# A change to a kernel

A Trainium2 kernel in Tile. Each change is traced through the code before it is run; then its result is given, and at the end why.

## The reference

~~~python
import numpy as np
import jax
import jax.numpy as jnp
def _softmax(x, axis=-1):
    return jax.nn.softmax(x, axis=axis)
def _gelu(x):
    return jax.nn.gelu(x, approximate=True)
def _silu(x):
    return jax.nn.silu(x)
def _sigmoid(x):
    return jax.nn.sigmoid(x)
def _layernorm(x, axis=-1, eps=1e-05):
    m = jnp.mean(x, axis=axis, keepdims=True)
    v = jnp.var(x, axis=axis, keepdims=True)
    return (x - m) / jnp.sqrt(v + eps)
def _scatter_add(tgt, idx, src, axis=0):
    return tgt.at[idx].add(src)
def _segment_sum(src, seg, n):
    return jax.ops.segment_sum(src, seg, n)
kernel_name = 'mk_gnn_resnorm_d1_gnn_r8_2c994b'
def setup_inputs(seed: int=0):
    np.random.seed(seed)
    _w = jnp.asarray
    def _rec_inputs():
        import jax
        import jax.numpy as jnp
        _gk = jax.random.key(seed)
        x = -0.0005121 + 1.001 * jax.random.normal(jax.random.fold_in(_gk, 1), (6250, 64), jnp.float32)
        _s = jax.random.randint(jax.random.fold_in(_gk, 2), (100000,), 0, 6250, jnp.int32)
        _d = jax.random.randint(jax.random.fold_in(_gk, 3), (100000,), 0, 6250, jnp.int32)
        _loop = jnp.arange(6250, dtype=jnp.int32)
        src = jnp.concatenate([_s, _d, _loop])
        dst = jnp.concatenate([_d, _s, _loop])
        _o = jnp.argsort(dst, stable=True)
        src = src[_o]
        dst = dst[_o]
        edge_attr_64 = 0.000189758 + 1.00013 * jax.random.normal(jax.random.fold_in(_gk, 12), (206250, 64), jnp.float32)
        return (x, src, dst, edge_attr_64)
    x, src, dst, edge_attr_64 = _rec_inputs()
    def _L0_gnn_setup():
        import jax, jax.numpy as jnp
        import numpy as np
        N_NODES = 6250
        N_EDGES = 100000
        IN_NODE = 64
        IN_EDGE = 64
        HIDDEN = 128
        OUT_NODE = 64
        def _linear_params(key, fan_in, fan_out):
            k1, k2 = jax.random.split(key)
            bound = 1.0 / np.sqrt(fan_in)
            W = jax.random.uniform(k1, (fan_out, fan_in), jnp.float32, -bound, bound)
            b = jax.random.uniform(k2, (fan_out,), jnp.float32, -bound, bound)
            return (W, b)
        key = jax.random.key(seed)
        ks = jax.random.split(key, 10)
        src_node_features = jax.random.normal(ks[0], (N_NODES, IN_NODE), jnp.float32)
        edge_index = jax.random.randint(ks[1], (2, N_EDGES), 0, N_NODES, dtype=jnp.int32).astype(jnp.int64)
        edge_attr = jax.random.normal(ks[2], (N_EDGES, IN_EDGE), jnp.float32)
        u = jax.random.normal(ks[3], (1, 16), jnp.float32)
        batch = jnp.zeros((N_NODES,), jnp.int64)
        W1a, b1a = _linear_params(ks[4], IN_NODE + IN_EDGE, HIDDEN)
        W1b, b1b = _linear_params(ks[5], HIDDEN, OUT_NODE)
        W2a, b2a = _linear_params(ks[6], IN_NODE + OUT_NODE, HIDDEN)
        W2b, b2b = _linear_params(ks[7], HIDDEN, OUT_NODE)
        Wr, br = _linear_params(ks[8], OUT_NODE + IN_NODE, OUT_NODE)
        return {'src_node_features': src_node_features, 'edge_index': edge_index, 'edge_attr': edge_attr, 'u': u, 'batch': batch, 'W1a': W1a, 'b1a': b1a, 'W1b': W1b, 'b1b': b1b, 'W2a': W2a, 'b2a': b2a, 'W2b': W2b, 'b2b': b2b, 'Wr': Wr, 'br': br}
    _L0_gnn_all = _L0_gnn_setup()
    _L0_gnn_in = {k: v for k, v in _L0_gnn_all.items() if k in ('u', 'W1a', 'b1a', 'W1b', 'b1b', 'W2a', 'b2a', 'W2b', 'b2b', 'Wr', 'br')}
    del _L0_gnn_all
    return {'x': x, 'src': src, 'dst': dst, 'edge_attr_64': edge_attr_64, 'L0_gnn_u': _L0_gnn_in['u'], 'L0_gnn_W1a': _L0_gnn_in['W1a'], 'L0_gnn_b1a': _L0_gnn_in['b1a'], 'L0_gnn_W1b': _L0_gnn_in['W1b'], 'L0_gnn_b1b': _L0_gnn_in['b1b'], 'L0_gnn_W2a': _L0_gnn_in['W2a'], 'L0_gnn_b2a': _L0_gnn_in['b2a'], 'L0_gnn_W2b': _L0_gnn_in['W2b'], 'L0_gnn_b2b': _L0_gnn_in['b2b'], 'L0_gnn_Wr': _L0_gnn_in['Wr'], 'L0_gnn_br': _L0_gnn_in['br']}
def reference(x, src, dst, edge_attr_64, L0_gnn_u, L0_gnn_W1a, L0_gnn_b1a, L0_gnn_W1b, L0_gnn_b1b, L0_gnn_W2a, L0_gnn_b2a, L0_gnn_W2b, L0_gnn_b2b, L0_gnn_Wr, L0_gnn_br):
    import jax
    import jax.numpy as jnp
    def _L0_gnn_ref(src_node_features, edge_index, edge_attr, u, batch, W1a, b1a, W1b, b1b, W2a, b2a, W2b, b2b, Wr, br):
        import jax, jax.numpy as jnp
        import numpy as np
        N_NODES = 6250
        N_EDGES = 100000
        IN_NODE = 64
        IN_EDGE = 64
        HIDDEN = 128
        OUT_NODE = 64
        def _linear_params(key, fan_in, fan_out):
            k1, k2 = jax.random.split(key)
            bound = 1.0 / np.sqrt(fan_in)
            W = jax.random.uniform(k1, (fan_out, fan_in), jnp.float32, -bound, bound)
            b = jax.random.uniform(k2, (fan_out,), jnp.float32, -bound, bound)
            return (W, b)
        n_nodes = src_node_features.shape[0]
        row, col = (edge_index[0], edge_index[1])
        msg = jnp.concatenate([src_node_features[col], edge_attr], axis=1)
        h = jax.nn.relu(msg @ W1a.T + b1a)
        h = h @ W1b.T + b1b
        sums = jax.ops.segment_sum(h, row, num_segments=n_nodes)
        counts = jax.ops.segment_sum(jnp.ones((h.shape[0],), h.dtype), row, num_segments=n_nodes)
        agg = sums / jnp.maximum(counts, 1.0)[:, None]
        z = jnp.concatenate([src_node_features, agg], axis=1)
        z = jax.nn.relu(z @ W2a.T + b2a)
        z = z @ W2b.T + b2b
        out = jnp.concatenate([z, src_node_features], axis=1) @ Wr.T + br
        return out
    edge_index = jnp.stack([src, dst])
    batch0 = jnp.zeros((6250,), jnp.int32)
    x = _layernorm(x + _L0_gnn_ref(x, edge_index, edge_attr_64, L0_gnn_u, batch0, L0_gnn_W1a, L0_gnn_b1a, L0_gnn_W1b, L0_gnn_b1b, L0_gnn_W2a, L0_gnn_b2a, L0_gnn_W2b, L0_gnn_b2b, L0_gnn_Wr, L0_gnn_br), axis=-1)
    return x
_drawn_inputs = setup_inputs
def setup_inputs(seed=0):
    import zlib
    import numpy as np
    out = dict(_drawn_inputs(seed))
    spreads = {}
    factors = {'edge_attr_64': 8.0,
     'L0_gnn_W1a': 8.0,
     'L0_gnn_b1a': 30.821,
     'L0_gnn_W1b': 8.0,
     'L0_gnn_b1b': 58.172,
     'L0_gnn_b2a': 28.271,
     'L0_gnn_b2b': 11.011,
     'L0_gnn_br': 4.291}
    for name, (base, spread) in spreads.items():
        noise = np.random.default_rng([zlib.crc32(name.encode()), seed]).standard_normal(out[name].shape)
        drawn = base * np.exp(spread * noise) if base else spread * noise
        out[name] = jnp.asarray(drawn.astype(out[name].dtype))
    for name, factor in factors.items():
        out[name] = (out[name] * factor).astype(out[name].dtype)
    return out
~~~

## The kernel

This version passes the check below. Parts that the changes do not touch are left out, as marked.

~~~python
from contextlib import ExitStack
import concourse.bass as bass
import concourse.tile as tile
from concourse import mybir
from concourse._compat import with_exitstack
from concourse.masks import make_identity
F32 = mybir.dt.float32
BF16 = mybir.dt.bfloat16
I32 = mybir.dt.int32
U16 = mybir.dt.uint16
AF = mybir.ActivationFunctionType
ALU = mybir.AluOpType
# ... lines 13 to 39 left out
):
# ... lines 41 to 44 left out
    NT = E // P
# ... lines 46 to 69 left out
    before = const.tile([P, P], F32, name="before")
    nc.vector.tensor_scalar(before, diff_i, 0.0, None, op0=ALU.is_gt)
# ... lines 72 to 207 left out
    ):
# ... lines 209 to 232 left out
        def scatter(idx, data):
# ... lines 234 to 239 left out
            tc.declare_no_dep(s.ins, group="slots", reason="each slot is written once")
# ... lines 241 to 311 left out
                    nc.tensor.matmul(ps[:, r, :], oh[:, r, j, :], rt[:, r, j, : D + 1], start=True, stop=True)
                if was is None:
                    nc.vector.tensor_copy(acc[:, :, j, :], ps)
                else:
                    for r in range(RUNS):
                        t = r * RUN + t0 + j
                        nc.vector.scalar_tensor_tensor(
                            acc[:, r, j, :], was[:, r, :], keep[:, t : t + 1], ps[:, r, :],
                            op0=ALU.mult, op1=ALU.add,
                        )
                was = acc[:, :, j, :]
            nc.scalar.dma_start(sums_v[:, :, t0 : t0 + RED, :], acc)
        nc.vector.tensor_copy(ends_at, was)
    with (
        tc.tile_pool(name="node1", bufs=1) as n1,
        tc.tile_pool(name="nw", bufs=3) as nw,
        tc.tile_pool(name="nw_ps", bufs=2, space=PSUM) as nps,
    ):
        for b in range(NB):
            nc.gpsimd.indirect_dma_start(
                out=agg[:, b, :],
                out_offset=None,
                in_=sums,
                in_offset=bass.IndirectOffsetOnAxis(ap=lastidx[:, b : b + 1], axis=0),
            )
        for r in range(RUNS - 1):
            part = n1.tile([P, NB, D + 1], F32, name="part")
            nc.vector.tensor_tensor(
                part,
                ends_at[:, r : r + 1, :].to_broadcast([P, NB, D + 1]),
                cross[:, r, :, None].to_broadcast([P, NB, D + 1]),
                op=ALU.mult,
            )
            nc.vector.tensor_add(agg, agg, part)
        xb = n1.tile([P, NB, D], F32, name="xb")
        nc.vector.tensor_add(xb, zin[:, :, :D], br_t[:, None, :].to_broadcast([P, NB, D]))
        rc = n1.tile([P, NB], F32, name="rc")
        y = n1.tile([P, NB, D], F32, name="y")
        mv = n1.tile([P, NB, 2], F32, name="mv")
        for b0 in range(0, NB, SUB):
            n = min(SUB, NB - b0)
            bs = slice(b0, b0 + n)
            nc.vector.tensor_scalar(rc[:, bs], agg[:, bs, D], 1.0, None, op0=ALU.max)
            nc.vector.reciprocal(rc[:, bs], rc[:, bs])
            nc.vector.tensor_tensor(
                zin[:, bs, D:], agg[:, bs, :D], rc[:, bs, None].to_broadcast([P, n, D]), op=ALU.mult
            )
            tr = nps.tile([P, SUB * P], F32, name="ntr")
            for j in range(n):
                nc.tensor.transpose(tr[:, j * P : (j + 1) * P], zin[:, b0 + j, :], ident)
            zT = nw.tile([P, SUB * P], F32, name="zT")
            nc.vector.tensor_copy(zT[:, : n * P], tr[:, : n * P])
            p1 = nps.tile([P, SUB * P], F32, name="np1")
            nc.tensor.matmul(p1[:, : n * P], w2a_t, zT[:, : n * P], start=True, stop=True)
            z1 = nw.tile([P, SUB * P], F32, name="z1")
            nc.scalar.activation(z1[:, : n * P], p1[:, : n * P], AF.Relu, bias=b2a_t)
            p2 = nps.tile([D, SUB * P], F32, name="np2")
            nc.tensor.matmul(p2[:, : n * P], w2b_t, z1[:, : n * P], start=True, stop=True)
            z2 = nw.tile([D, SUB * P], F32, name="z2")
            nc.scalar.activation(z2[:, : n * P], p2[:, : n * P], AF.Identity, bias=b2b_t)
            p3 = nps.tile([P, SUB, D], F32, name="np3")
            for j in range(n):
                js = slice(j * P, (j + 1) * P)
                nc.tensor.matmul(p3[:, j, :], z2[:, js], wrz_t, start=True, stop=False)
                nc.tensor.matmul(p3[:, j, :], zT[:D, js], wrx_t, start=False, stop=True)
            nc.vector.tensor_add(y[:, bs, :], p3[:, :n, :], xb[:, bs, :])
            st = nw.tile([P, SUB, 6], F32, name="st")
            for j in range(n):
                nc.vector.bn_stats(st[:, j, :], y[:, b0 + j, :])
                nc.vector.bn_aggr(mv[:, b0 + j, :], st[:, j, :])
        rstd = n1.tile([P, NB], F32, name="rstd")
        nc.scalar.activation(rstd, mv[:, :, 1], AF.Sqrt, bias=eps)
        nc.vector.reciprocal(rstd, rstd)
        for b in range(NB):
            nc.vector.tensor_scalar(
                y[:, b, :], y[:, b, :], mv[:, b, 0:1], rstd[:, b : b + 1], op0=ALU.subtract, op1=ALU.mult
            )
        nc.sync.dma_start(out[: NF * P].rearrange("(b p) f -> p b f", p=P), y[:, :NF, :])
        nc.sync.dma_start(out[NF * P :], y[:REM, NF, :])
NG = 13
WIN = 64
STEP = 77
EPOCHS = (82, 17, 14, 7, 4)
NEAR = 8
Y_AHEAD = 32
HEAD = 117
FULL = (4, 8, 12, 16, 18)
BIG = 2.0**20
LATE = 4
BUFS = 3
RD = 6
# ... lines 403 to 409 stand in the diff
REST = 336
AT = (5, 12)
FAR = -1000.0
def order_of(ngr):
    return [i * STEP % ngr for i in range(ngr)]
@with_exitstack
def fast_path(
    ctx: ExitStack,
    tc: tile.TileContext,
    flag: bass.AP,
    xT: bass.AP,
    srcT: bass.AP,
    dst: bass.AP,
    first: bass.AP,
    edgeT: bass.AP,
    w1b: bass.AP,
    w2b: bass.AP,
    w1aT: bass.AP,
    b1a: bass.AP,
    w1bT: bass.AP,
    b1b: bass.AP,
    w2aT: bass.AP,
    b2a: bass.AP,
    w2bT: bass.AP,
    b2b: bass.AP,
    wrT: bass.AP,
    br: bass.AP,
    out: bass.AP,
):
    nc = tc.nc
    D, N = xT.shape
    H = w1aT.shape[1]
    NT = srcT.shape[1]
    E = NT * P
    NB = N // P + 1
    NGR = NT // NG
    REM = N - (NB - 1) * P
    NE = len(EPOCHS)
    W = H + 2
    BLK = NG
    HALF = -(-NB // 2)
    T = BLK + 1
    order = order_of(NGR)
    assert NT % NG == 0 and NGR == sum(EPOCHS) and HEAD % BLK == 0 and sorted(order) == list(range(NGR))
    class Epoch:
        pass
    class Step:
        def __init__(self, epoch, at, lo, hi):
            self.epoch, self.at, self.lo, self.hi = epoch, at, lo, hi
    def by_bin(of_bin, of_rest):
        return [of_bin] * (NB - 1) + [of_rest]
    def edges_of(b, n):
        nodes = min(N, (b + 1) * P) - b * P
        mean = n * BLK * P * nodes * (1 / N - 1 / E)
        return nodes, mean, SPREAD * mean**0.5
    def low_of(b, n):
        _, mean, dev = edges_of(b, n)
        return max(0, int(mean - dev)) // P
    epochs, at_blk = [], 0
    for e, n in enumerate(EPOCHS):
        ep_ = Epoch()
        ep_.first, ep_.end = at_blk, at_blk + n
        at_blk += n
        taken = order[ep_.first : ep_.end]
        def top_of(b):
            nodes, mean, dev = edges_of(b, n)
            own = [
                min((g + 1) * N / NGR, b * P + nodes) - max(g * N / NGR, b * P)
                for g in taken
            ]
            own = sum(v for v in own if v > 0)
            rest = E % N if b == NB - 1 and NGR - 1 in taken else 0
            return -(-int(mean + own + rest + dev + 2 * SPREAD) // P)
        ep_.cap = by_bin(max(top_of(b) for b in range(NB - 1)), top_of(NB - 1))
        ep_.low = by_bin(low_of(0, n), low_of(NB - 1, n))
        ep_.steps, lo = [], by_bin(0, 0)
        for t in FULL if e == 0 else ():
            at = next(k for k in range(n) if low_of(0, k) >= t)
            hi_ = by_bin(t, low_of(NB - 1, at))
            ep_.steps.append(Step(ep_, at, lo, hi_))
            lo = hi_
        assert all(a <= b for a, b in zip(lo, ep_.low))
        ep_.steps.append(Step(ep_, ep_.end, lo, ep_.cap))
        epochs.append(ep_)
    steps = [st for ep_ in epochs for st in ep_.steps]
    PADT = max(c - l for ep_ in epochs[:BUFS] for c, l in zip(ep_.cap, ep_.low))
    STRIDE = max(epochs[0].cap) * P
    for e, ep_ in enumerate(epochs[BUFS:]):
        assert all(a >= b for a, b in zip(epochs[e % BUFS].cap, ep_.cap))
    const = ctx.enter_context(tc.tile_pool(name="fconst", bufs=1))
    dram = ctx.enter_context(tc.tile_pool(name="fdram", bufs=1, space=DRAM))
    buffers = [dram.tile([NB * STRIDE, W], F32, name=f"rows{i}") for i in range(BUFS)]
    for e, ep_ in enumerate(epochs):
        ep_.rows = buffers[e % BUFS]
    relt = dram.tile([NGR, NG * P], BF16, name="relt")
    ytab = dram.tile([NB * P, H], F32, name="ytab")
    by_edge = ctx.enter_context(ExitStack())
    ep = by_edge.enter_context(tc.tile_pool(name="fedge", bufs=1))
    base_i = const.tile([1, NGR], I32, name="base_i")
    nc.sync.dma_start(base_i, first.rearrange("(o g) -> o g", o=1))
    rt_all = ep.tile([P, READS, RD * W], F32, name="rt")
    rts = [rt_all[:, i, :].rearrange("p (t f) -> p t f", f=W) for i in range(READS)]
    def lent(i, n):
        return rt_all.rearrange("p i f -> p (i f)")[:, i : i + n]
    src_i = lent(0, NT).bitcast(I32)
    nc.sync.dma_start(src_i[:, :HEAD], srcT[:, :HEAD])
    near_i = const.tile([P, NEAR], I32, name="near_i")
    nc.sync.dma_start(near_i[D:, :], first[:NEAR].rearrange("(o g) -> o g", o=1).to_broadcast([WIN, NEAR]))
    def load(ap, name):
        t = const.tile(list(ap.shape), F32, name=name)
        nc.sync.dma_start(t, ap)
        return t
    def column(ap, name):
        t = const.tile([ap.shape[0], 1], F32, name=name)
        nc.sync.dma_start(t, ap.rearrange("(p o) -> p o", o=1))
        return t
# ... lines 526 to 532 stand in the diff
    zT = const.tile([P, NB * P], F32, name="zT")
    near = lent(2 * NT + NG * P * 3 // 2, NEAR * WIN).rearrange("p (g w) -> p g w", w=WIN)
    nc.vector.memset(zT[:D, N:], 0.0)
    iota_i = const.tile([P, P], I32, name="iota_i")
    nc.gpsimd.iota(iota_i, pattern=[[1, P]], base=0, channel_multiplier=0)
    diff_i = const.tile([P, P], I32, name="diff_i")
    nc.gpsimd.iota(diff_i, pattern=[[1, P]], base=0, channel_multiplier=-1)
    eye_b = const.tile([P, P], F32, name="eye_b")
    nc.vector.tensor_scalar(eye_b, diff_i, 0.0, BIG, op0=ALU.is_equal, op1=ALU.mult)
    ones = const.tile([P, P], F32, name="ones")
    nc.vector.memset(ones, 1.0)
    part_i = const.tile([P, 1], I32, name="part_i")
    nc.gpsimd.iota(part_i, pattern=[[0, 1]], base=0, channel_multiplier=1)
    part_f = const.tile([P, 1], F32, name="part_f")
    nc.vector.tensor_copy(part_f, part_i)
    nc.gpsimd.memset(near[: D + 1], 1.0)
    for e, ep_ in enumerate(epochs):
        ep_.tot = const.tile([P, 2 * HALF], F32, name=f"tot{e}")
    win_i = const.tile([1, NGR], I32, name="win_i")
    nc.vector.tensor_scalar(win_i, base_i, float(N - WIN), None, op0=ALU.min)
    hi = ep.tile([P, NT], BF16, name="hi")
    lo = ep.tile([P, NT], BF16, name="lo")
    rowidx = ep.tile([P, NT], I32, name="rowidx")
    def bins(c0, c1):
        tmp_i = lent(NT, NT)[:, c0:c1].bitcast(I32)
        nc.vector.tensor_scalar(tmp_i, src_i[:, c0:c1], 7, None, op0=ALU.arith_shift_right)
        nc.vector.tensor_copy(hi[:, c0:c1], tmp_i)
        nc.vector.tensor_scalar(tmp_i, src_i[:, c0:c1], P - 1, None, op0=ALU.bitwise_and)
        nc.scalar.copy(lo[:, c0:c1], tmp_i)
    ident = const.tile([P, P], F32, name="ident")
    make_identity(nc, ident)
    padrow = const.tile([P, PADT * W], F32, name="padrow")
    nc.gpsimd.memset(padrow, 0.0)
    eps = const.tile([P, 1], F32, name="eps")
    nc.gpsimd.memset(eps, EPS)
    part = const.tile([P, NB, H + 1], F32, name="part")
    with (
        tc.tile_pool(name="orow", bufs=1) as op,
        tc.tile_pool(name="oh", bufs=3) as ohp,
        tc.tile_pool(name="node", bufs=4) as nodep,
        tc.tile_pool(name="cps", bufs=1, space=PSUM) as cpp,
        tc.tile_pool(name="slotp", bufs=1, space=PSUM) as slpp,
        tc.tile_pool(name="sps", bufs=2, space=PSUM) as spp,
        tc.tile_pool(name="hps", bufs=3, space=PSUM) as hp,
    ):
        by_slot = ctx.enter_context(ExitStack())
        rp = by_slot.enter_context(tc.tile_pool(name="rhs", bufs=1))
        slp = by_slot.enter_context(tc.tile_pool(name="slot", bufs=2))
        slp1 = by_slot.enter_context(tc.tile_pool(name="slot1", bufs=1))
        rest = const.tile([P, REST], F32, name="rest")
        orows = [op.tile([P, BLK, W], F32, name=f"orow{i}") for i in range(ROWS)]
        for r in orows:
            nc.gpsimd.memset(r[:, :, H], 1.0)
        rhss = [rp.tile([P, NG * P], F32, name=f"rhs{i}") for i in range(EDGES)]
        def edges(g):
            nc.sync.dma_start(rhss[g % EDGES][:D, :], edgeT[:, g * NG * P : (g + 1) * NG * P])
        dst_i = lent(2 * NT, NG * P)[:NGR].bitcast(I32)
        rel = lent(2 * NT + NG * P, NG * P // 2)[:NGR].bitcast(BF16)
        out_of = const.tile([P, 2], F32, name="out_of")
        nc.vector.memset(out_of, 0.0)
        at_i = const.tile([NGR, 1], I32, name="at_i")
        at_f = const.tile([NGR, 1], F32, name="at_f")
        def load_x():
            half = NB // 2 * P
            nc.sync.dma_start(
                zT[D : D + 1, :].rearrange("o (b p) -> o b p", p=P), ones[:1, None, :].to_broadcast([1, NB, P])
            )
            nc.sync.dma_start(zT[:D, :half], xT[:, :half])
            nc.sync.dma_start(zT[:D, half:N], xT[:, half:])
        def load_dst():
            nc.sync.dma_start(at_i, first.rearrange("(g o) -> g o", o=1))
            nc.sync.dma_start(dst_i, dst.rearrange("(g e) -> g e", e=NG * P))
        def places_in_windows():
            nc.vector.tensor_scalar(at_f, at_i, float(N - WIN), None, op0=ALU.min)
            nc.vector.tensor_scalar(rel, dst_i, at_f, None, op0=ALU.subtract)
            nc.sync.dma_start(relt, rel)
        yv = ytab.rearrange("(b p) h -> p b h", p=P)
        def y_rows(b_lo, b_hi):
            for b0 in range(b_lo, b_hi, SUB):
                n = min(SUB, b_hi - b0)
# ... lines 613 to 639 left out
        near_f = steady[:, P + 2 + HALF * T :][:, :NEAR]
# ... lines 641 to 752 left out
        def group(g):
            rhs = rhss[g % EDGES]
            if g < NEAR:
                all_of = dst[g * NG * P : (g + 1) * NG * P].rearrange("(o e) -> o e", o=1)
                s = nc.sync.dma_start(rhs[D:, :].bitcast(I32), all_of.to_broadcast([WIN, NG * P]))
                edges(g)
                w = nc.sync.value_load(win_i[0:1, g : g + 1], min_val=0, max_val=N - WIN)
                nc.sync.dma_start(near[:D, g, :], xT[:, bass.ds(w, WIN)])
                return rhs, None, mv[g % MV]
            edges(g)
            half = NG * P // 2
            rel = rhs[D:, :].bitcast(BF16).rearrange("p (h e) -> p h e", h=2)[:, :, half:]
            s = nc.sync.dma_start(
                rel, relt[g : g + 1, :].rearrange("o (h e) -> o h e", h=2).to_broadcast([WIN, 2, half])
            )
            w = nc.sync.value_load(win_i[0:1, g : g + 1], min_val=0, max_val=N - WIN)
            m = mv[g % MV]
            nc.sync.dma_start(m[D:, :], ytab[bass.ds(w, WIN), :])
            return rhs, rel, m
        def columns(g):
            rhs, rel, _ = made[g]
            if g < NEAR:
# ... lines 775 to 783 left out
        def window(g):
            ps = hp.tile([P, H], F32, name="h_ps")
            nc.tensor.matmul(ps[D:, :], near[: D + 1, g, :], w1x_t, start=True, stop=True)
            nc.scalar.copy(mv[g % MV][D:, :], ps[D:, :])
        made = {}
        def hidden(k, parts):
            orow = orows[k % ROWS]
            rhs, _, m = made[k]
# ... lines 792 to 797 left out
        def scatter(ep_, k):
            e, orow = epochs.index(ep_), orows[k % ROWS]
            for j in range(BLK):
# ... lines 801 to 807 left out
                tc.declare_no_dep(s.ins, group=f"slots{e}", reason="each slot is written once")
# ... lines 809 to 813 left out
                for i, st in enumerate(ep_.steps[:-1]):
                    if st.at <= k:
                        tc.declare_no_dep(s.ins, group=f"reads{i}", reason="later edges have later slots")
                if k < EARLY:
                    tc.declare_no_dep(s.ins, group="cleared", reason="no edge has these slots yet")
# ... lines 819 to 826 left out
        def clear(e, i):
# ... lines 828 to 831 left out
            for b0, b1 in parts:
# ... lines 833 to 839 left out
                if e == 0:
                    tc.declare_no_dep(s.ins, group="slots0", reason="no edge has these slots yet")
                    tc.add_to_no_dep_group("cleared", s.ins)
                    cleared.append(s.ins)
        def read(k, st, b0, nb, t0, n):
            rt = rts[state["rt"] % READS][:, : nb * n, :]
# ... lines 846 to 850 left out
            if st is not st.epoch.steps[-1]:
                for j in range(st.at, k + 1):
                    tc.declare_no_dep(s.ins, group=f"block{j}", reason="later edges have later slots")
# ... lines 854 to 900 left out
                b += nb
            return res
        def groups_of(st):
            res, bins_, tiles = [], 0, 0
            for b, nb, t0, n in reads_of(st):
                c = nb * (st.hi[b] - st.lo[b])
                if t0 == st.lo[b]:
                    if not res or bins_ + nb > SUMS or tiles + c > TILES:
                        res.append([])
                        bins_, tiles = 0, 0
                    bins_, tiles = bins_ + nb, tiles + c
                res[-1].append((b, nb, t0, n))
            return res
        class Sums:
            def __init__(self, k, st, reads):
                self.st, self.reads = st, [(*r, read(k, st, *r)) for r in reads]
                self.b0 = reads[0][0]
                self.nb = reads[-1][0] + reads[-1][1] - self.b0
        issued, marked, totals = [], [], []
        def mark():
            if issued:
                g = issued.pop(0)
                g.oh = nodes_of(g.st, g.reads)
                marked.append(g)
        def collect(n):
            while len(totals) > n:
                g = totals.pop(0)
                to = part[:, g.b0 : g.b0 + g.nb, :]
                if g.st is steps[0]:
                    nc.scalar.copy(to, g.ps[:, : g.nb, :])
                else:
                    nc.vector.tensor_add(to, to, g.ps[:, : g.nb, :])
        def sum_next():
            if not marked:
                mark()
            g = marked.pop(0)
            g.ps = spp.tile([P, SUMS, H + 1], F32, name="sum_ps")
            summed(g.st, g.reads, g.oh, lambda b: g.ps[:, b - g.b0, :])
            totals.append(g)
            mark()
            collect(1)
            return g
        epoch_of = [ep_ for ep_ in epochs for _ in range(ep_.end - ep_.first)]
        groups_at = [[] for _ in range(NGR + LATE)]
        for st, after in zip(steps, steps[1:]):
            grs = groups_of(st)
            n = after.at - st.at
            for i in range(n):
                groups_at[st.at + LATE + i] = [(st, g) for g in grs[i * len(grs) // n : (i + 1) * len(grs) // n]]
        to_issue = []
        def issue(k):
            while to_issue and sum(len(g.reads) for g in issued + marked) + len(to_issue[0][1]) <= READS:
                issued.append(Sums(k, *to_issue.pop(0)))
        clears = {5 + 2 * i: (0, i) for i in range(CLEAR)}
        for e in range(1, BUFS):
            clears.update({8 * e + 2 + 2 * i: (e, i) for i in range(CLEAR)})
        assert max(clears) < EPOCHS[0] and 5 + 2 * CLEAR <= EARLY
        nq = zT
        xr = const.tile([P, NB, D], F32, name="xr")
        def nodes_ahead(b0):
            n = min(SUB, NB - b0)
            cols = slice(b0 * P, (b0 + n) * P)
            qp = hp.tile([P, SUB * P], F32, name="h_ps")
            nc.tensor.matmul(qp[:, : n * P], w2x_t, zT[: D + 1, cols], start=True, stop=True)
            xp = hp.tile([P, 2, SUB, D], F32, name="h_ps")
            for j in range(n):
                b = slice((b0 + j) * P, (b0 + j + 1) * P)
                nc.tensor.matmul(xp[:, 0, j, :], zT[: D + 1, b], wrx_t, start=True, stop=True)
            nc.vector.tensor_scalar(nq[:, cols], qp[:, : n * P], -1.0, None, op0=ALU.mult)
            nc.scalar.copy(xr[:, b0 : b0 + n, :], xp[:, 0, :n, :])
            for j in range(n):
                b = slice((b0 + j) * P, (b0 + j + 1) * P)
                nc.tensor.matmul(xp[:, 1, j, :], nq[:, b], nwzz_t, start=True, stop=True)
            nc.vector.tensor_add(xr[:, b0 : b0 + n, :], xr[:, b0 : b0 + n, :], xp[:, 1, :n, :])
        in_order = ctx.enter_context(ExitStack())
        in_order.enter_context(
            tc.manual_schedule(
                engines={
                    mybir.EngineType.PE, mybir.EngineType.Activation, mybir.EngineType.DVE, mybir.EngineType.SP,
                    mybir.EngineType.Pool,
# ... lines 981 to 995 stand in the diff
            if k == 0:
                hidden(k, ((0, 4), (4, 3), (7, 3), (10, 3)))
                window(1)
                columns(1)
                ahead = bins_of(1)
            if k + 1 < NGR:
                counts = counts_of(*ahead)
            if k > 0:
                hidden(k, ((0, 4), (4, 3), (7, 3)))
            if k + 2 < NEAR:
                window(k + 2)
            if k == NEAR - 6:
                load_x()
                load_dst()
            if k + 2 < NGR:
                columns(k + 2)
                ahead = bins_of(k + 2)
            if k == NEAR - 5:
                nc.sync.dma_start(src_i[:, HEAD:], srcT[:, HEAD:])
            if k == NEAR - 2:
                bins(HEAD, NT)
                for i, o in enumerate((ALU.min, ALU.max)):
                    nc.vector.tensor_reduce(out_of[:NGR, i : i + 1], rel, axis=mybir.AxisListType.X, op=o)
            if k == 1:
                wn1b, wn2b = load(w1b, "wn1b"), load(w2b, "wn2b")
                b1b_c, b2b_c = column(b1b, "b1b_c"), column(b2b, "b2b_c")
                w2x_t = const.tile([D + 1, H], F32, name="w2x_t")
                nc.sync.dma_start(w2x_t[:D, :], w2aT[:D])
                nc.sync.dma_start(w2x_t[D:, :], b2a.rearrange("(o p) -> o p", o=1))
                w2m_t = load(w2aT[D:], "w2m_t")
                wrz_t = load(wrT[:D], "wrz_t")
                wrx_t = const.tile([D + 1, D], F32, name="wrx_t")
                nc.sync.dma_start(wrx_t[:D, :], wrT[D:])
                nc.sync.dma_start(wrx_t[D:, :], br.rearrange("(o p) -> o p", o=1))
            if k == 4:
                wps = hp.tile([P, P], F32, name="h_ps")
                nc.tensor.matmul(wps, wn1b, w2m_t, start=True, stop=True)
                wam_t = const.tile([P, P], F32, name="wam_t")
                nc.vector.tensor_copy(wam_t, wps)
                wps = hp.tile([P, D], F32, name="h_ps")
                nc.tensor.matmul(wps, wn2b, wrz_t, start=True, stop=True)
                wzz_t = const.tile([P, D], F32, name="wzz_t")
                nc.vector.tensor_copy(wzz_t, wps)
                nwzz_t = const.tile([P, D], F32, name="nwzz_t")
                nc.vector.tensor_scalar(nwzz_t, wps, -1.0, None, op0=ALU.mult)
                wps = hp.tile([P, H + D], F32, name="h_ps")
                nc.tensor.matmul(wps[D : D + 1, :H], b1b_c, w2m_t, start=True, stop=True)
                nc.tensor.matmul(wps[D : D + 1, H:], b2b_c, wrz_t, start=True, stop=True)
                nc.vector.tensor_add(w2x_t[D:, :], w2x_t[D:, :], wps[D : D + 1, :H])
                nc.vector.tensor_add(wrx_t[D:, :], wrx_t[D:, :], wps[D : D + 1, H:])
                nc.vector.tensor_add(wrx_t[:D, :], wrx_t[:D, :], ident[:D, :D])
            if 0 <= k - PRE < -(-NB // SUB):
                nodes_ahead((k - PRE) * SUB)
# ... lines 1049 to 1054 stand in the diff
                    issue(k)
                if i == 0 and k + 1 < NGR:
                    slots(k + 1, counts)
                if i == min(1, max(due, 1) - 1):
                    if k > 0:
                        hidden(k, ((10, 3),))
                    made.pop(k)
                    scatter(ep_, k)
            if due == 0:
                collect(0)
            if k == NEAR - 5:
                y_rows(0, Y_AHEAD)
            if k == NEAR - 4:
                y_rows(Y_AHEAD, NB)
                places_in_windows()
        for k in range(NGR, NGR + LATE):
            to_issue += groups_at[k]
            issue(k)
            while issued or marked:
                sum_next()
                issue(k)
        last = steps[-1]
        NF = N // P
        by_slot.close()
        with tc.tile_pool(name="nw", bufs=3) as nw:
            class Nodes:
                def __init__(self, g):
                    self.b0, self.nb = g.b0, g.nb
                    self.bins = slice(g.b0, g.b0 + g.nb)
                    self.cols = slice(g.b0 * P, (g.b0 + g.nb) * P)
                def means(self):
                    rc = nw.tile([P, SUMS], F32, name="rc")[:, : self.nb]
                    nc.vector.tensor_scalar(rc, part[:, self.bins, H], 1.0, None, op0=ALU.max)
                    nc.vector.reciprocal(rc, rc)
                    self.agg = nw.tile([P, SUMS, H], F32, name="agg")
                    for j in range(self.nb):
                        nc.scalar.activation(
                            self.agg[:, j, :], part[:, self.b0 + j, :H], AF.Copy, scale=rc[:, j : j + 1]
                        )
                def turned(self):
                    tr = hp.tile([P, SUMS * P], F32, name="h_ps")
                    for j in range(self.nb):
                        nc.tensor.transpose(tr[:, j * P : (j + 1) * P], self.agg[:, j, :], ident)
                    self.aT = nw.tile([P, SUMS * P], F32, name="aT")[:, : self.nb * P]
                    nc.scalar.copy(self.aT, tr[:, : self.nb * P])
                def layer(self):
                    p1 = hp.tile([P, SUMS * P], F32, name="h_ps")[:, : self.nb * P]
                    nc.tensor.matmul(p1, wam_t, self.aT, start=True, stop=True)
                    nc.vector.tensor_max(nq[:, self.cols], nq[:, self.cols], p1)
                def residual(self):
                    p3 = hp.tile([P, SUMS, D], F32, name="h_ps")
                    for j in range(self.nb):
                        b = slice((self.b0 + j) * P, (self.b0 + j + 1) * P)
                        nc.tensor.matmul(p3[:, j, :], nq[:, b], wzz_t, start=True, stop=True)
                    y = self.y = nw.tile([P, SUMS, D], F32, name="y")
                    nc.vector.tensor_add(y[:, : self.nb, :], p3[:, : self.nb, :], xr[:, self.bins, :])
                    st = nw.tile([P, SUMS, 6], F32, name="st")
                    self.mvr = nw.tile([P, SUMS, 2], F32, name="mvr")
                    for j in range(self.nb):
                        nc.vector.bn_stats(st[:, j, :], y[:, j, :])
                    for j in range(self.nb):
                        nc.vector.bn_aggr(self.mvr[:, j, :], st[:, j, :])
                def written(self):
                    n, y, mvr, b0 = self.nb, self.y, self.mvr, self.b0
                    rstd = nw.tile([P, SUMS], F32, name="rstd")
                    nc.scalar.activation(rstd[:, :n], mvr[:, :n, 1], AF.Sqrt, bias=eps)
                    nc.vector.reciprocal(rstd[:, :n], rstd[:, :n])
                    off = nw.tile([P, SUMS], F32, name="off")
                    nc.vector.scalar_tensor_tensor(
                        off[:, :n], mvr[:, :n, 0], -1.0, rstd[:, :n], op0=ALU.mult, op1=ALU.mult
                    )
                    for j in range(n):
                        nc.scalar.activation(
                            y[:, j, :], y[:, j, :], AF.Identity, bias=off[:, j : j + 1], scale=rstd[:, j : j + 1]
                        )
                    full = min(n, NF - b0)
                    if full > 0:
                        nc.sync.dma_start(
                            out[b0 * P : (b0 + full) * P].rearrange("(b p) f -> p b f", p=P), y[:, :full, :]
                        )
                    if full < n:
                        nc.sync.dma_start(out[NF * P :], y[:REM, full, :])
            to_issue += [(last, g) for g in groups_of(last)]
            n_last, on_way = len(to_issue), []
            for i in range(n_last + 5):
                issue(NGR)
                if i < n_last:
                    on_way.append(Nodes(sum_next()))
                else:
                    collect(0)
                issue(NGR)
                for lag, stage in enumerate(("means", "turned", "layer", "residual", "written"), 1):
                    if 0 <= i - lag < n_last:
                        getattr(on_way[i - lag], stage)()
            in_order.close()
            nc.vector.tensor_scalar(bad[:, 0:1], out_of[:, 0:1], 0.0, None, op0=ALU.is_lt)
            nc.vector.tensor_scalar(bad[:, 1:2], out_of[:, 1:2], float(WIN - 1), None, op0=ALU.is_gt)
            for ep_ in epochs:
                wrong(ep_.tot, ep_.cap, ALU.is_gt, nw)
                wrong(ep_.tot, ep_.low, ALU.is_lt, nw)
            past = nw.tile([P, 1], F32, name="past")
            nc.vector.tensor_scalar(past, part_f, float(REM), None, op0=ALU.is_ge)
            cnt_all = nw.tile([P, NB], F32, name="cnt_all")
            nc.vector.tensor_copy(cnt_all, part[:, :, H])
            nc.vector.tensor_add(cnt_all[:, NB - 1 :], cnt_all[:, NB - 1 :], past)
            none = nw.tile([P, NB], F32, name="none")
            nc.vector.tensor_scalar(
                none, cnt_all, 0.5, None, op0=ALU.is_lt, op1=ALU.add, accum_out=bad[:, 2:3]
            )
            assert state["bad"] <= NBAD
            bad_ps = slpp.tile([P, NBAD], F32, name="cnt_ps")
            nc.tensor.matmul(bad_ps, ones, bad, start=True, stop=True)
            sum_bad = nw.tile([P, 1], F32, name="sum_bad")
            nc.vector.tensor_reduce(sum_bad, bad_ps, axis=mybir.AxisListType.X, op=ALU.add)
            nc.vector.tensor_scalar(flag, sum_bad, 1.0e6, None, op0=ALU.min)
    by_edge.close()
_WEIGHTS = ["W1a", "b1a", "W1b", "b1b", "W2a", "b2a", "W2b", "b2b", "Wr", "br"]
def kernel(**inputs):
    import numpy as np
    import concourse.bacc as bacc
    from concourse.bass_utils import run_bass_kernel_spmd
    x, src, dst, edge = (np.asarray(inputs[k]) for k in ("x", "src", "dst", "edge_attr_64"))
    n, e = x.shape[0], src.shape[0]
    rest = -e % (P * GRP)
    src = np.pad(src, (0, rest), constant_values=n)
    dst = np.pad(dst, (0, rest), constant_values=n - 1)
    edge = np.pad(edge, ((0, rest), (0, 0)))
    of = (np.asarray(order_of(src.size // (P * NG)))[:, None] * (P * NG) + np.arange(P * NG)).reshape(-1)
    src_o, dst_o, edge_o = src[of], dst[of], edge[of]
    arrays = {
        "x": x,
        "src": src,
        "dst": dst,
        "edge": edge,
        "xT": x.T,
        "srcT": src_o.reshape(-1, P).T,
        "dst_o": dst_o,
        "first": dst_o[:: P * NG],
        "edgeT": edge_o.T,
    }
    for k in ("W1b", "W2b"):
        arrays[k.lower()] = np.asarray(inputs["L0_gnn_" + k])
# ... lines 1197 to 1203 stand in the diff
    }
    ap = {k[3:]: v for k, v in ap.items()}
    out = nc.dram_tensor("out_dram", x.shape, F32, kind="ExternalOutput").ap()
    weights = [ap[k] for k in _WEIGHTS]
    with tile.TileContext(nc) as tc:
        with tc.tile_pool(name="flag", bufs=1) as fp:
            flag = fp.tile([P, 1], I32, name="flag")
            fast_path(
                tc, flag, *[ap[k] for k in ("xT", "srcT", "dst_o", "first", "edgeT", "w1b", "w2b")], *weights, out
            )
            odd = nc.values_load(flag[0:1, 0:1], min_val=0, max_val=1000000)
            with tc.If(odd > 0):
                general_path(tc, *[ap[k] for k in ("x", "src", "dst", "edge")], *weights, out)
    return run_bass_kernel_spmd(nc, [arrays], core_ids=[0]).results[0]["out_dram"]
~~~

## The check

Each version is built for the chip and then run in the instruction-level simulator with its race detector on. The run must end, and the outputs must be finite and agree with the reference within bounds. A version can fail by a data race, a semaphore race, a deadlock, NaN or inf, wrong values, a read of memory that it has not written, or a refusal by the build. The simulator fills memory that was never written with NaN and refuses most reads of bytes that still belong to an earlier tile. Tile gives a tile its slot at its first write; tiles of one tag take their slots in the order in which the code first writes them, while other ready work may be reordered; a deadlock over slots is found when the kernel is built.

## Change 1, to the kernel above

~~~diff
--- before.py
+++ after.py
@@ -403,7 +403,7 @@
 SUMS, TILES = 3, 14
 SEG = 9
 PRE = 6
-ROWS, EDGES, READS = 5, 4, 9
+ROWS, EDGES, READS = 5, 5, 9
 SPREAD = 4.8
 EARLY = 14
 CLEAR = 4
@@ -526,7 +526,7 @@
     w1x_t = const.tile([D + 1, H], F32, name="w1x_t")
     nc.scalar.dma_start(w1x_t[:D, :], w1aT[:D])
     nc.scalar.dma_start(w1x_t[D:, :], b1a.rearrange("(o p) -> o p", o=1))
-    MV = 4
+    MV = EDGES
     mvs = const.tile([P, MV, H], F32, name="mv")
     nc.scalar.dma_start(mvs[:D], w1aT[D:, None, :].to_broadcast([D, MV, H]))
     mv = [mvs[:, i, :] for i in range(MV)]
@@ -981,15 +981,13 @@
                 }
             )
         )
-        for g in range(3):
+        for g in range(EDGES - 1):
             made[g] = group(g)
         window(0)
         counts = counts_of(*bins_of(0))
         columns(0)
         slots(0, counts)
         for k, ep_ in enumerate(epoch_of):
-            if k + 3 < NGR:
-                made[k + 3] = group(k + 3)
             due = len(issued) + len(marked) + len(to_issue)
             to_issue += groups_at[k]
             nc.scalar.copy(orows[k % ROWS][:, :, H + 1], lo[:, k * BLK : (k + 1) * BLK])
@@ -1049,6 +1047,8 @@
             if k in clears:
                 clear(*clears[k])
             issue(k)
+            if k + EDGES - 1 < NGR:
+                made[k + EDGES - 1] = group(k + EDGES - 1)
             for i in range(max(due, 1)):
                 if due > 0:
                     sum_next()
@@ -1197,7 +1197,7 @@
     for k in _WEIGHTS:
         arrays[k] = np.asarray(inputs["L0_gnn_" + k]).T
     arrays = {f"in_{k}": np.ascontiguousarray(a) for k, a in arrays.items()}
-    nc = bacc.Bacc("TRN2", target_bir_lowering=False, num_devices=1)
+    nc = bacc.Bacc("TRN2", target_bir_lowering=False, num_devices=1, dynamic_dma_scratch_size=8192)
     ap = {
         k: nc.dram_tensor(k, a.shape, mybir.dt.from_np(a.dtype), kind="ExternalInput").ap()
         for k, a in arrays.items()
~~~

### Trace

1. The diff, hunk by hunk.
   - `EDGES` goes 4 to 5, so there is one more `rhs{i}` tile of `[P, NG * P]` F32 and the index is `g % 5`.
   - `MV = EDGES`: `mvs` grows from `[P, 4, H]` to `[P, 5, H]`, and the index is `g % 5`.
   - The prologue issues groups 0 to 3, formerly 0 to 2. The `group(k + 3)` at the top of trip k is removed.
   - `group(k + EDGES - 1)`, that is `group(k + 4)`, is added after `issue(k)` and before the sums, `scatter`, and the tail of the trip.
   - `dynamic_dma_scratch_size=8192` is passed to `Bacc`.
   - No PSUM bank or hand-written semaphore changes.

2. Space. The new `rhs` costs 13 * 128 * 4 = 6656 bytes per partition, and the fifth `mv` row costs 128 * 4 = 512, together 7168. The Trainium skill's SBUF page puts the DMA-descriptor scratch at 16 KiB per partition. If the new size is per partition, 8192 bytes come back, more than the growth. The full total cannot be formed from the printed lines.

3. Does the smaller scratch break the Pool DMAs? The debugging page says too many descriptors for the carveout can hang. The scatter's DMA lines are left out, and the skill does not say how many descriptors 8192 holds. This stays open as a small risk.

4. Ring reuse of `rhss`.
   - Trip 0: group 4 goes to slot 4, which is unused.
   - Trip 1: group 5 goes to slot 0, last used by group 0. The remaining part, `hidden(0, ...)`, ran in trip 0, and `made.pop(0)` followed.
   - Middle trip 60: group 64 goes to slot 4, as did group 59, whose last part `hidden(k, ((10, 3),))` ran in trip 59.
   - Last: k = 119 issues group 123 into slot 3, where group 118 is finished. From k = 120 the guard `k + EDGES - 1 < NGR` is false.
   - The writes follow the old reads in program order, so Tile orders them. This closes.

5. Ring reuse of `mv`. `window(k + 2)` writes `mv[(k + 2) % 5]` and `group(k + 4)` writes `mv[(k + 4) % 5]`, the slot of k - 1. Slots k, k + 1 and k + 2 are distinct from it. The fixed half `mvs[:D]` is filled for all `MV` rows by one broadcast. This closes.

6. Are the groups present when needed? Trip 0 calls `columns(1)` and `columns(2)`, with `made[0..3]` present. Trip 1 calls `columns(3)`, present. Every later `columns(k + 2)` finds a group issued in trip k - 2. `near[:D, g, :]` for g = 7 is loaded in trip 3, and `window(7)` runs in trip 5. This closes.

7. Does the first group with g >= `NEAR` still come after its tables? With `NEAR = 8`, `group(8)` takes the branch that reads `relt[g : g + 1, :]` and `ytab[bass.ds(w, WIN), :]`.
   - Before: `k + 3 == 8` at the top of trip 5.
   - After: `k + 4 == 8` in trip 4, just after `issue(4)`.
   - The writer of `relt` is `nc.sync.dma_start(relt, rel)` in `places_in_windows()`, called under `if k == NEAR - 4`, which is k == 4, at the end of the trip.
   - So the read of `relt[8:9, :]` precedes in the code the only printed write of `relt`. Tile's dependencies follow program order, so the pair becomes write-after-read, and the read waits for no writer. SP is also among the engines in `manual_schedule`, so nothing moves the write ahead.

8. The same check for `ytab`. `y_rows(0, Y_AHEAD)` at k = 3 covers bins 0 to 31, rows 0 to 4095. `y_rows(Y_AHEAD, NB)` comes at the end of trip 4. Group 8 has original number 8 * 77 % 124 = 120. Since dst is sorted, its window starts near 120 / 124 * 6250 = 6048, far beyond row 4095. Those rows are unwritten as well when read. The unwritten `ytab` rows would go to `m[D:, :]`, an operand of the hidden matmul, and carry NaN on if the read itself were let through.

9. Later groups: `group(9)` is issued in trip 5, after both table writes, so it is sound. Only group 8 is misplaced, and it is so on every schedule.

10. Weighing. The rings close by the one-trip distance in steps 4 and 5. The scratch size is only possible trouble. The certain fault is group 8 reading `relt`, then `ytab`, before either place has been written. The first event is the read of never-written DRAM. NaN in the output is its consequence and the second candidate. A refusal or deadlock over a tile read before its first write is less likely. The forecast is a failure by reading unwritten memory.

Verdict before the run: it reads memory that it has not written, or goes out of bounds (chance of passing: 4 in 100).

### Result

The version produced NaN or inf.

~~~text
NonfiniteError: relt_67 has 106496 nan elements, 100%
~~~

## Trying a fix

Step 7 found it: `relt_67` is `relt`, and 106496 = 64 * 1664, `WIN` copies of one `NG * P` row, all NaN: `group(8)`'s broadcast ahead of `places_in_windows()`. A repair can put group 8 alone after both tables; the other groups keep their earlier issue.

~~~diff
--- before.py
+++ after.py
@@ -1048,5 +1048,5 @@
                 clear(*clears[k])
             issue(k)
-            if k + EDGES - 1 < NGR:
+            if k + EDGES - 1 < NGR and k + EDGES - 1 != NEAR:
                 made[k + EDGES - 1] = group(k + EDGES - 1)
             for i in range(max(due, 1)):
@@ -1068,4 +1068,5 @@
                 y_rows(Y_AHEAD, NB)
                 places_in_windows()
+                made[NEAR] = group(NEAR)
         for k in range(NGR, NGR + LATE):
             to_issue += groups_at[k]
~~~

Group 8 now follows the `ytab` and `relt` writes at the end of trip 4, the order of the passing kernel, and `columns(8)` in trip 6 still finds it. Its slot 3 was last used by group 3, finished in trip 3. Group 9 follows in trip 5. The fifth slots, the early issue and the scratch size stay. The remaining risk is the halved scratch or a left-out line that counts on four slots; both look small. Chance of passing: 87 in 100.

The patched version passed the check.

The run confirms that holding back group 8 alone removes the NaN; the patched version was not run on a chip. The patch cures the fault: in trip 4 the `relt` and `ytab` writes now stand before `group(8)` in the code. It gives up only group 8's earlier issue. Moving the `NEAR - 4` table writes ahead of the issue line is another place to mend, untested. The halved scratch was not tested alone.

## Why change 1 failed

The deciding rule is that a read must follow its write in the code. It comes from Tile's tracking, which makes a load wait only for writers that the code places before it. Before the change, the top of trip 5 came after the table writes that end trip 4, and that protected these lines. A chip would be harmed: group 8 would use stale DRAM bytes for its places and its `ytab` rows (not run).

The trace in hindsight. The forecast before the run had the right cause. Step 10 ranked the unwritten read first and NaN second, whereas the check reports that same read as NaN at `relt`. Step 7 decided it. Step 8's `ytab` fault follows from the printed calls to `y_rows`, whose writing lines are left out, and the message does not name it; the patched version has neither, as `group(8)` now follows both writes. Steps 2 and 3 rested on an unformed space total and left-out scatter lines; the patched version keeps the smaller scratch, so the check accepts it.

To carry over. When a prefetch distance grows or its call moves within a loop, find the first group that reads a table built inside the loop, and compare its new trip and place in that trip with the table's write.
